# A change to a kernel

A Trainium2 kernel in raw Bass. Each change is traced through the code before it is run; then its result is given, and at the end why.

## The inputs

From the reference program:

~~~python
kernel_name = 'mk_seq_postln_d1_jaxref_r4_309a5f'
~~~

The reference program's inputs, by name, type and shape:

~~~text
L0_attn_x: float32 [8, 512, 256]
L0_attn_in_proj_w: float32 [512, 256]
L0_attn_in_proj_b: float32 [512]
L0_attn_conv_w: float32 [256, 1, 4]
L0_attn_conv_b: float32 [256]
L0_attn_bc_w: float32 [32, 256]
L0_attn_bc_b: float32 [32]
L0_attn_dt_w: float32 [256, 256]
L0_attn_dt_b: float32 [256]
L0_attn_A_log: float32 [256, 16]
L0_attn_D: float32 [256]
L0_attn_out_w: float32 [256, 256]
L0_attn_out_b: float32 [256]
L0_attn_ln_g: float32 [256]
L0_attn_ln_b: float32 [256]
L0_ffn_router_weight: float32 [8, 256]
L0_ffn_router_bias: float32 [8]
L0_ffn_gate_up_proj: float32 [8, 1024, 256]
L0_ffn_gate_up_proj_bias: float32 [8, 1024]
L0_ffn_down_proj: float32 [8, 256, 512]
L0_ffn_down_proj_bias: float32 [8, 256]
~~~

## The kernel

This version passes the check below. Parts that the changes do not touch are left out, as marked.

~~~python
from contextlib import ExitStack
import numpy as np
import concourse.bass as bass
from concourse import mybir
F32 = mybir.dt.float32
F32R = mybir.dt.float32r
BF16 = mybir.dt.bfloat16
U32 = mybir.dt.uint32
I32 = mybir.dt.int32
ALU = mybir.AluOpType
ACT = mybir.ActivationFunctionType
AX = mybir.AxisListType
P = 128
SEQS, LEN, D = 8, 512, 256
TOKENS = SEQS * LEN
STATE, TAPS = 16, 4
HALVES = D // P
CHPG = P // STATE
GROUPS = D // CHPG
SLOTS = STATE
TT = LEN // P
EPS = 1e-5
E, TOPK, INNER = 8, 4, 512
ALPHA, LIMIT = 1.702, 7.0
TOP = ALPHA * LIMIT / (1.0 + float(np.exp(-ALPHA * LIMIT)))
TILE = 512
SUBS = TILE // P
ROW = 272
COL_TOKEN, COL_WEIGHT = D, D + 1
QUEUE = TOKENS + TILE
CH = INNER // P
KD = D // P
W_GU, W_D, W_B = KD * 2 * INNER, CH * D, 2 * CH + D
W_ALL = W_GU + W_D + W_B
class Seq:
    def __init__(self, half, off):
        self.off, self.half = off, half
        self.n = 2 * half + off
        self.p = off % 2
        self.use = half + off // 2
    def at(self, d):
        return Seq(self.half, self.off + d)
class Round:
# ... lines 44 to 52 left out
        self.last = like == Round.LAST
# ... lines 54 to 58 left out
    def block(self, name):
        start = sum(len(Round(Seq(0, i), i).blocks()) for i in range(Round.FIRST, self.like))
        k = start + self.blocks().index(name)
        return k % 2, k // 2 + 1
ROUNDS = [Round(Seq(0, i), i) for i in range(Round.FIRST, Round.LAST + 1)]
def constants():
    p = np.arange(P)
    col = np.arange(P)
    c = {}
    c["pick"] = (p[:, None] < STATE) & (col[None, :] == CHPG * p[:, None] + CHPG - 1)
    c["b_or_c"] = p[:, None] // STATE == np.arange(2)[None, :]
    c["ident"] = p[:, None] == col[None, :]
    c["before"] = p[:, None] < col[None, :]
    c["ones"] = np.ones((P, P))
    e = np.arange(E)
    c["lower"] = np.broadcast_to(e[None, :] < e[:, None], (P, E, E))
# ... lines 75 to 81 stand in the diff
EARLY, EARLY_SEQS = 6, 5
assert EARLY_SEQS * LEN * TOPK - E * (TILE - 1) > (EARLY - 1) * TILE
TILES = TOKENS * TOPK // TILE + E
PLANNED = TILES + 2
CONSTANTS = constants()
class Steps:
# ... lines 88 to 93 left out
    def step(self, ins):
        self.k += 1
        k = self.k
        ins.then_inc(self.sem, 1)
        yield
        self.eng.wait_ge(self.sem, self.base + k)
# ... lines 100 to 102 left out
        for c in list(chains):
            if next(c, "end") == "end":
                chains.remove(c)
NW = 2 * D + D + D + 2 * STATE
# ... lines 107 to 113 stand in the diff
def build(nc, ctx, ins, out):
    def sem(name):
        return ctx.enter_context(nc.semaphore(name))
    def sb(name, *shape, dt=F32, at=ctx):
        return at.enter_context(nc.sbuf_tensor(name, [P, *shape], dt))
    def part(tensor, at, *shape):
        n = int(np.prod(shape))
        letters = "abc"[:len(shape)]
        text = f"p ({' '.join(letters)}) -> p {' '.join(letters)}"
        return tensor[:, at:at + n].rearrange(text, **dict(zip(letters, shape)))
    def ps(name, cols, at=ctx):
        return at.enter_context(nc.psum_tensor(name, [P, cols], F32))
    queues = nc.dram_tensor("queues", [E * QUEUE + TILE, ROW], F32).ap()
    total = nc.dram_tensor("total", [TOKENS + TILE, D], F32).ap()
    bc_rows = nc.dram_tensor("bc_rows", [2, STATE, 2, LEN], F32).ap()
# ... lines 129 to 133 left out
    small = sb("small", sum(int(np.prod(shape)) for _, *shape in SMALL))
    at, small_parts = 0, {}
    for name, *shape in SMALL:
        small_parts[name] = part(small, at, *shape)
        at += int(np.prod(shape))
    (ident, raw_rate, b_bc, b_or_c, b_in, b_conv, b_dt, skip, tap, wr, lower, upper, slot, c_queue, c_spill, token,
     ln_g, ln_b, b_router) = small_parts.values()
    FIRST_COLS = sum(int(np.prod(shape)) for _, *shape in FIRST_SMALL)
    scrap = sb("scrap", 3)
    neg_half = sb("neg_half", TT)
    expert_i = sb("expert_i", PLANNED, dt=I32)
    row_i = sb("row_i", PLANNED, dt=I32)
    base_i = sb("base_i", E, dt=I32)
    pairs_i = sb("pairs_i", 1, dt=I32)
# ... lines 148 to 150 left out
    first_rows = sb("first_rows", SUBS, ROW)
    rows = [sb(f"rows{i}", TT, ROW) for i in range(2)]
    pad = sb("pad", SUBS, ROW)
    expo = sb("expo", HALVES, LEN)
    rest = sb("rest", HALVES, LEN)
# ... lines 156 to 158 left out
    top = sb("top", TT)
    ex = sb("ex", TT, E)
    den = sb("den", 2, TT)
    place = sb("place", TT, E)
# ... lines 163 to 168 stand in the diff
    share = [sb(f"share{i}", SUBS) for i in range(2)]
    one = ctx.enter_context(ExitStack())
    IN, DT_, OUT, BC = 0, 2 * D, 3 * D, 4 * D
    taps = sb("taps", HALVES * TAPS, P, at=one)
    set_up = sb("set_up", 2 * P + D, at=one)
    c_before, ones_f, b_out = set_up[:, 0:P], set_up[:, P:2 * P], set_up[:, 2 * P:2 * P + D]
    reorder = sb("reorder", P, at=one)
    table = sb("table", 1, at=one)
    rate_t = sb("rate_t", HALVES, P, at=one)
    rate = sb("scan_rate", HALVES, STATE, at=one)
    skip_w = sb("skip_w", HALVES, P, at=one)
    A = KD * LEN
    xt = part(first_raw, 0, KD, LEN)
    xpad = part(first_raw, 2 * A, HALVES, TAPS - 1 + LEN)
    relu = part(first_raw, A, HALVES, LEN)
    xc = [sb(f"xc{i}", HALVES, LEN, at=one) for i in range(2)]
    sg = [sb(f"sg{i}", HALVES, LEN, at=one) for i in range(2)]
    RING, AHEAD = 4, 6
    SKEW = 14
    bc = [part(tile, SKEW, 2, 2, LEN).bitcast(F32) for tile in (first_wh, first_wl)]
    bc += [part(sb(f"bc{i}", 4 * LEN + 16, at=one), SKEW, 2, 2, LEN) for i in range(2, RING)]
    bc_out = sb("bc_out", LEN, at=one)
    b_bc2 = sb("b_bc2", 1, at=one)
    b_rest = sb("b_rest", D, at=one)
    b_part = sb("b_part", D, dt=BF16, at=one)
    dt = [sb(f"dt{i}", HALVES, LEN, at=one) for i in range(2)]
    decay = [sb(f"decay{i}", 2, LEN, at=one) for i in range(AHEAD)]
    state = [sb(f"state{i}", 2, LEN, at=one) for i in range(4)]
    read = sb("read", 4, 2, LEN, at=one)
    w = sb("w", KD, NW, at=one)
    before = sb("before", P, dt=BF16, at=one)
# ... lines 200 to 206 stand in the diff
    squares = sb("squares", TT, D, dt=BF16, at=one)
    neg_mean = sb("neg_mean", 2, TT, at=one)
    neg_16th = sb("neg_16th", 2, TT, at=one)
    norm_c = sb("norm_c", 3, TT, at=one)
    rstd = sb("rstd", 2, TT, at=one)
    x1t = sb("x1t", KD, LEN, at=one)
    logp = x1t
    cmp = sb("cmp", TT, E, E, at=one)
    last_stats = sb("last_stats", TT, 6, at=one)
    last_mv = sb("last_mv", 2, TT, 2, at=one)
    last_neg = sb("last_neg", 2, TT, at=one)
    pone = ctx.enter_context(ExitStack())
    p_bank = [ps(f"p_bank{i}", 512, at=pone) for i in range(2)]
    p_u = ps("p_u", HALVES * LEN, at=pone)
    p_bu = ps("p_bu", 2 * LEN, at=pone)
    p_y = [ps(f"p_y{i}", LEN, at=pone) for i in range(2)]
# ... lines 223 to 235 left out
    s_normed1, s_scaled, s_x1 = (sem(n) for n in ("s_normed1", "s_scaled", "s_x1"))
    s_offset, s_t, s_less = sem("s_offset"), sem("s_t"), sem("s_less")
    s_route, s_rexp, s_chosen, s_index = (sem(n) for n in ("s_route", "s_rexp", "s_chosen", "s_index"))
    s_last_stats, s_last_mv, s_last_eps, s_last_rstd, s_last_z = (
        sem(n) for n in ("s_last_stats", "s_last_mv", "s_last_eps", "s_last_rstd", "s_last_z"))
    s_table = sem("s_table")
    s_scrap = sem("s_scrap")
    s_left = sem("s_left")
# ... lines 244 to 250 stand in the diff
    first_loads.append((small[:, 0:FIRST_COLS], ins["small"][:, 0:FIRST_COLS]))
    loads = [(w[:, k, DT_:NW], ins["weights"][k, :, DT_:NW]) for k in range(KD)]
    loads += [(reorder[:, :], ins["pick"]), (small[:, FIRST_COLS:], ins["small"][:, FIRST_COLS:]),
              (set_up[:, :], ins["set_up"])]
    FIRST_SETUP, SETUP = 16 * len(first_loads), 16 * len(loads)
    def after(eng, s, n):
        if not isinstance(n, int) or n > 0:
# ... lines 258 to 264 left out
    def of_state(t, which):
        return row_of(t, which).unsqueeze(1).broadcast_to([P, HALVES, LEN])
    def halves_done(s, t):
        return HALVES * (SLOTS * s.n + t + 1)
    def flat(ap):
        return ap.rearrange("p a b -> p (a b)")
    def full(eng, r, name):
        bank, n = r.block(name)
        eng.wait_ge(bank_full[bank], n)
        return p_bank[bank], bank_read[bank]
    c_tile, past = part(flat(expo[:, :, :]), 0, PLANNED, E), part(flat(expo[:, :, :]), PLANNED * E, 2, PLANNED, E)
# ... lines 276 to 280 left out
    one.close()
# ... lines 282 to 323 left out
    def make_padding(dve):
        dve.memset(pad[:, :, :], 0.0).then_inc(s_ends, 1)
        dve.wait_ge(s_ends, 1)
        dve.tensor_copy(pad[:, :, COL_TOKEN].bitcast(I32), c_spill[:, :]).then_inc(s_ends, 1)
# ... lines 328 to 376 left out
    def copy_weights(act, t, part):
# ... lines 378 to 382 left out
        at = slice(part * GU // 2, (part + 1) * GU // 2) if part < 2 else slice(GU, NWE)
        act.activation(wh[t.p][:, at], raw_w[t.p][:, at], ACT.Copy).then_inc(s_wh, 1)
    def rest_of_weights(dve, t, part):
        dve.wait_ge(s_wh, 3 * t.n + 1 + part)
# ... lines 387 to 390 left out
        at = slice(part * GU // 2, (part + 1) * GU // 2) if part < 2 else slice(GU, NWE)
        last = dve.tensor_tensor(wl[t.p][:, at], raw_w[t.p][:, at], wh[t.p][:, at].bitcast(F32), ALU.subtract)
        if part > 0:
            last.then_inc(s_wl, 1)
    def transpose_tile(pe, t):
        pe.wait_ge(s_rows[t.p], 16 * (t.use + 1))
        after(pe, s_xl, KD * t.n)
        for k in range(KD):
            for a in range(SUBS):
                mm = pe.transpose(p_x[k][:, a * P:(a + 1) * P], xq[t.p][:, a, k * P:(k + 1) * P], ident[:, :])
            mm.then_inc(s_tr, 1)
    AHEAD_OF_LOOP = CH
    def up_projection(pe, t, i):
# ... lines 404 to 408 left out
        for to, at in ((p_g[i % 2], i * P), (p_up[i % 2], INNER + i * P)):
            for k in range(KD):
                c = k * 2 * INNER + at
                for m, (w, v) in enumerate(((wh, xh), (wh, xl), (wl, xh))):
                    mm = pe.matmul(to[:, :], w[t.p][:, c:c + P], v[t.p][:, k, :],
                                   start=(k == 0 and m == 0), stop=(k == KD - 1 and m == 2))
        mm.then_inc(s_gu, 1)
# ... lines 416 to 434 left out
    def copy_product(act, t, i):
# ... lines 436 to 438 left out
        act.activation(ah[:, i, :], a_v[i % 2][:, :], ACT.Copy).then_inc(s_ah, 1)
    def copy_tile(act, t, k):
# ... lines 441 to 443 left out
        act.activation(xh[t.p][:, k, :], p_x[k][:, :], ACT.Copy).then_inc(s_xh, 1)
# ... lines 445 to 452 left out
    def copy_tokens(dve, t):
# ... lines 454 to 456 left out
        dve.tensor_copy(tokens_of(t)[:, :], xq[t.p][:, :, COL_TOKEN].bitcast(I32)).then_inc(s_tok, 1)
    def copy_share(act, t, expert):
        act.wait_ge(s_rows[t.p], 16 * (t.use + 1))
        act.activation(share[t.p][:, :], xq[t.p][:, :, bass.ds(expert + COL_WEIGHT, 1)].rearrange("p a b -> p (a b)"),
                       ACT.Copy).then_inc(s_share, 1)
# ... lines 462 to 479 left out
    def write_spare_rows(sp):
        sp.dma_start(queues[E * QUEUE:, :].rearrange("(p a) c -> p a c", a=SUBS), pad[:, :, :]).then_inc(s_pad, 16)
        sp.dma_start(total[TOKENS:, :].rearrange("(p a) d -> p a d", a=SUBS), pad[:, :, 0:D]).then_inc(s_spare, 16)
    def write_ends(sp, some):
        for e in some:
            row = sp.value_load(base_i[0:1, e:e + 1], min_val=e * QUEUE, max_val=e * QUEUE + TOKENS)
            sp.dma_start(queues[bass.ds(row, TILE), :].rearrange("(p a) c -> p a c", a=SUBS), pad[:, :, :]).then_inc(s_pad, 16)
    def pe_stage1(pe):
# ... lines 488 to 491 left out
        def order_rate():
            pe.wait_ge(s_const, SETUP)
            for h in range(HALVES):
                mm = pe.transpose(p_y[h][0:STATE, 0:P], raw_rate[:, STATE * h:STATE * (h + 1)], ident[:, :])
            mm.then_inc(s_order, 1)
        def place_rate():
            pe.wait_ge(s_set_act, 1)
            for h in range(HALVES):
                for a in reversed(range(CHPG)):
                    shift = CHPG - 1 - a
                    mm = pe.matmul(p_u[0:P - shift, STATE * h:STATE * (h + 1)], reorder[0:STATE, shift:P],
                                   rate_t[0:STATE, h, STATE * a:STATE * (a + 1)], start=(a == CHPG - 1), stop=(a == 0),
                                   skip_group_check=True)
            mm.then_inc(s_order, 1)
# ... lines 506 to 509 left out
        def product(out, weight, rhs, stop=True):
            for k in range(KD):
                mm = pe.matmul(out, weight(k), rhs(k), start=(k == 0), stop=(k == KD - 1 and stop))
# ... lines 513 to 520 left out
        def convolve(r, h, some):
# ... lines 522 to 528 left out
            for j in some:
                mm = pe.matmul(p_bank[b][:, :], taps[:, TAPS * h + j, :], xpad[:, h, j:j + LEN],
                               start=(j == 0), stop=(j == TAPS - 1))
            if TAPS - 1 in some:
                mm.then_inc(bank_full[b], 1)
# ... lines 534 to 538 left out
        def sum_states(s, t):
            n = SLOTS * s.n + t
            if t == 0:
                after(pe, s_y, s.n)
                for h in range(HALVES):
                    pe.matmul(p_y[h][:, :], skip_w[:, h, :], xc[s.p][:, h, :], start=True, stop=False)
            pe.wait_ge(s_read, n + 1)
            for h in range(HALVES):
                mm = pe.matmul(p_y[h][:, :], ident[:, :], read[:, t % 4, h, :], start=False, stop=(t == SLOTS - 1))
            mm.then_inc(s_added, 1)
        def project_out(r, b):
# ... lines 550 to 553 left out
            for i in range(2):
# ... lines 555 to 560 left out
                mm = pe.matmul(to, ident[:, :], x[:, 2 * b + i, :], start=False, stop=True)
            mm.then_inc(done, 1)
        def transpose_rows(r, k):
            bank, done = block(r, f"tr{k}")
# ... lines 565 to 571 stand in the diff
            for k in range(KD):
                src, n = r.block(f"tr{k}")
                pe.wait_ge(bank_read[src], n)
            for t in range(TT):
                for k in range(KD):
                    mm = pe.matmul(bank[:, t * E:(t + 1) * E], x1t[:, k, t * P:(t + 1) * P], wr[:, k, :],
                                   start=(k == 0), stop=(k == KD - 1))
            mm.then_inc(done, 1)
        def count(r):
            bank, done = block(r, "cnt")
            pe.wait_ge(s_chosen, r.s.at(-2).n + 1)
            pe.matmul(bank[:, 0:(TT + 1) * E], before[:, :], flat(chosen[:, :, :]), start=True, stop=False,
                      skip_group_check=True)
            for t in range(TT):
                n = TT - t
                mm = pe.matmul(bank[:, (t + 1) * E:(TT + 1) * E], ones[:, :],
                               chosen[:, t:t + 1, :].broadcast_to([P, n, E]), start=False, stop=(t == TT - 1),
                               skip_group_check=True)
            mm.then_inc(done, 1)
        for r in ROUNDS:
            for t in range(SLOTS):
# ... lines 593 to 623 left out
                if r.a and t in (5, 6):
                    half = TAPS // 2 * (t - 5)
# ... lines 626 to 640 left out
    def act_stage1(act):
# ... lines 642 to 652 left out
        def rate_exp():
            act.wait_ge(s_order, 2)
            act.activation(flat(rate[:, :, :]), p_u[:, 0:GROUPS], ACT.Exp).then_inc(s_set_act, 1)
# ... lines 656 to 668 left out
        def silu(r):
# ... lines 670 to 673 left out
            if r.like == Round.FIRST:
                act.activation(table[:, :], table[:, :], ACT.Copy).then_inc(s_silu, 1)
            else:
                act.activation(flat(xc[s.p][:, :, :]), flat(xc[s.p][:, :, :]), ACT.Silu).then_inc(s_silu, 1)
        def silu_gate(r):
# ... lines 679 to 682 left out
            act.activation(flat(sg[s.p][:, :, :]), flat(sg[s.p][:, :, :]), ACT.Silu).then_inc(s_sg, 1)
# ... lines 684 to 689 left out
        def softplus_exp(r):
# ... lines 691 to 693 left out
            act.activation(flat(expo[:, :, :]), flat(expo[:, :, :]), ACT.Exp, scale=-1.0).then_inc(s_exp, 1)
            store_bc(r)
            act.wait_ge(s_exp, s.n + 1)
            act.activation(flat(rest[:, :, :]), flat(expo[:, :, :]), ACT.Identity, bias=1.0).then_inc(s_t, 1)
            if r.like > Round.FIRST:
                act.wait_ge(s_t, s.n + 1)
                act.activation(flat(rest[:, :, :]), flat(rest[:, :, :]), ACT.Identity, bias=1.0, scale=-1.0).then_inc(s_less, 1)
        def softplus_log(r):
            if r.d:
                full(act, r, "rt")
            act.activation(flat(logp[:, :, :]), flat(expo[:, :, :]), ACT.Ln, bias=1.0).then_inc(s_log, 1)
# ... lines 705 to 713 left out
        def decays(s, t):
# ... lines 715 to 717 left out
            for h in range(HALVES):
                act.activation(decay[(SLOTS * s.n + t) % AHEAD][:, h, 1:LEN], dt[s.p][:, h, 1:LEN], ACT.Exp, scale=rate[:, h, t:t + 1])\
                   .then_inc(s_decay, 1)
        def load_x(r):
            s = r.s
            after(act, s_residual, s.n)
            act.dma_start(x[:, :, :], ins["x"][bass.ds(s.n, 1), :, :].rearrange("s (t p) d -> (s p) t d", p=P))\
               .then_inc(s_x, 16)
        def start_total(r):
# ... lines 727 to 733 stand in the diff
                t = 2 * b + i
                last = act.activation(z[:, t, :], bank[:, i * D:(i + 1) * D], ACT.Copy, accum_out=row_sum[:, 0, t:t + 1])
            last.then_inc(done, 1)
        def variance(r, which):
# ... lines 738 to 744 left out
            act.activation(neg_16th[:, which, :], row_sum[:, which, :], ACT.Copy, scale=-1.0 / (16 * D))
            act.activation(neg_mean[:, which, :], row_sum[:, which, :], ACT.Copy, scale=-1.0 / D).then_inc(s_mean, 1)
# ... lines 747 to 751 left out
        def apply_norm(s, which, to, done):
            act.wait_ge(s_rstd, 2 * s.n + which + 1)
            for t in range(TT):
                last = act.activation(to[:, t, 0:D], z[:, t, :], ACT.Identity, bias=neg_mean[:, which, t:t + 1],
                                      scale=rstd[:, which, t:t + 1])
            last.then_inc(done, 1)
# ... lines 758 to 764 stand in the diff
            act.activation(x1t[:, k, :], bank[:, :], ACT.Copy).then_inc(done, 1)
        def router_exp(r):
            s = r.s.at(-2)
            act.wait_ge(s_rexp, 2 * s.n + 1)
            act.activation(flat(ex[:, :, :]), flat(ex[:, :, :]), ACT.Exp).then_inc(s_rexp, 1)
        DECAYS = {0: (2,), 1: (3,), 2: (4, 5), 3: (6,), 4: (7, 8), 5: (9, 10), 6: (11,), 9: (12,), 10: (13,),
                  12: (14,), 13: (15,)}
        for r in ROUNDS:
            for t in range(SLOTS):
# ... lines 774 to 789 left out
                if r.a and t == 7:
                    store_conv(r, 1)
                    silu(r)
                    if r.b:
                        silu_gate(ROUNDS[ROUNDS.index(r) - 1])
# ... lines 795 to 798 left out
                if r.b and not r.a and t == 7:
                    silu_gate(ROUNDS[ROUNDS.index(r) - 1])
# ... lines 801 to 858 left out
    def dve_setup(dve):
# ... lines 860 to 862 left out
        for i in range(HALVES * TAPS):
            dve.tensor_scalar(taps[:, i, :], ident[:, :], tap[:, i // TAPS, i % TAPS:i % TAPS + 1], None, ALU.mult)
# ... lines 865 to 867 left out
        steps = Steps(dve, s_raw, 0, 10)
        steps.then(dve.tensor_tensor(b_bc[:, :], b_bc[:, :], b_or_c[:, :], ALU.mult))
        dve.tensor_reduce(b_bc2[:, :], b_bc[:, :], AX.X, ALU.add).then_inc(s_set_dve, 1)
        dve.wait_ge(s_const, SETUP)
        steps.then(dve.tensor_tensor(b_rest[:, :], b_out[:, :], ln_b[:, :], ALU.subtract))
        steps.then(dve.memset(b_parts[:, :], 0.0))
        for i in range(3):
# ... lines 875 to 877 left out
            steps.then(dve.scalar_tensor_tensor(b_parts[:, :], b_part[:, :], ident[:, i:i + 1], b_parts[:, :],
                                                ALU.mult, ALU.add))
    def dve_setup_rest(dve):
# ... lines 881 to 885 left out
        dve.tensor_copy(before[:, :], c_before)
        dve.tensor_copy(ones[:, :], ones_f)
        dve.memset(scrap[:, 2:3], 0.0).then_inc(s_left, 1)
# ... lines 889 to 894 stand in the diff
        for i in range(AHEAD):
            last = dve.memset(decay[i][:, :, 0:1], 0.0)
        last.then_inc(s_set_dve, 1)
# ... lines 898 to 900 left out
    def dve_stage1(dve):
        dve_setup(dve)
        def softplus_rest(r):
            s = r.s.at(1)
            dve.wait_ge(s_t, s.n + 1)
            dve.scalar_tensor_tensor(flat(rest[:, :, :]), flat(rest[:, :, :]), -1.0, flat(expo[:, :, :]),
                                     ALU.add, ALU.subtract).then_inc(s_rest, 1)
        def add_log(r):
            s = r.s.at(1)
            dve.wait_ge(s_log, s.n + 1)
            dve.tensor_tensor(flat(relu[:, :, :]), flat(relu[:, :, :]), flat(logp[:, :, :]), ALU.add).then_inc(s_sum, 1)
        def scan_inputs(r):
# ... lines 913 to 915 left out
            dve.tensor_tensor(flat(dt[s.p][:, :, :]), flat(relu[:, :, :]), flat(rest[:, :, :]),
                              ALU.subtract if r.like == Round.FIRST else ALU.add).then_inc(s_dt, 1)
        def drive(r):
# ... lines 919 to 922 left out
            dve.tensor_tensor(p_u[:, :], flat(dt[s.p][:, :, :]), flat(xc[s.p][:, :, :]), ALU.mult).then_inc(s_u, 1)
# ... lines 924 to 931 left out
        def scan(s, t, h):
# ... lines 933 to 936 left out
            dve.tensor_tensor_scan(state[t % 4][:, h, :], decay[(SLOTS * s.n + t) % AHEAD][:, h, :], p_bu[:, h * LEN:(h + 1) * LEN],
                                   0.0, ALU.mult, ALU.add).then_inc(s_state, 1)
# ... lines 939 to 945 left out
        def residual(r):
            s = r.s.at(-1)
            dve.wait_ge(s_scaled, s.n + 1)
            for t in range(TT):
                last = dve.scalar_tensor_tensor(z[:, t, :], z[:, t, :], 1.0, x[:, t, :], ALU.mult, ALU.add,
                                                accum_out=row_sum[:, 1, t:t + 1])
            last.then_inc(s_residual, 1)
        def last_moments(which, source):
# ... lines 954 to 961 left out
            dve.tensor_scalar(last_mv[:, which, :, 1], last_mv[:, which, :, 1], EPS, None, ALU.add)
            dve.tensor_scalar(last_neg[:, which, :], last_mv[:, which, :, 0], -1.0, None, ALU.mult).then_inc(s_last_eps, 1)
            dve.wait_ge(s_last_eps, which + 1)
        def last_norm1(r):
# ... lines 966 to 969 left out
            for t in range(TT):
                last = dve.scalar_tensor_tensor(z[:, t, :], projected(t), last_neg[:, 0, t:t + 1], ln_g[:, :],
                                                ALU.add, ALU.mult)
# ... lines 973 to 978 left out
            for t in range(TT):
                last = dve.scalar_tensor_tensor(z[:, t, :], z[:, t, :], rstd[:, 0, t:t + 1], x[:, t, :], ALU.mult, ALU.add)
            last.then_inc(s_last_z, 1)
        def last_norm2(r):
# ... lines 983 to 992 stand in the diff
            s = r.s.at(-2)
            bank, done = full(dve, r, "rt")
            dve.tensor_tensor(lg[:, :, :], bank[:, 0:TT * E].rearrange("p (t e) -> p t e", e=E),
                              b_router[:, :].unsqueeze(1).broadcast_to([P, TT, E]), ALU.add).then_inc(done, 1)
# ... lines 997 to 1000 left out
            yield from steps.step(dve.tensor_tensor(cmp[:, :, :, :], other, own, ALU.subtract))
            dve.tensor_reduce(top[:, :], lg[:, :, :], AX.X, ALU.max)
            yield from steps.step(dve.tensor_tensor(cmp[:, :, :, :], cmp[:, :, :, :],
                                                    lower[:, :, :].unsqueeze(1).broadcast_to([P, TT, E, E]), ALU.is_gt))
            yield from steps.step(dve.tensor_reduce(rank[:, :, :], cmp[:, :, :, :], AX.X, ALU.add))
            dve.tensor_scalar(chosen[:, 0:TT, :], rank[:, :, :], float(TOPK), None, ALU.is_lt).then_inc(s_chosen, 1)
            dve.tensor_tensor(ex[:, :, :], lg[:, :, :], top[:, :].unsqueeze(2).broadcast_to([P, TT, E]), ALU.subtract)\
               .then_inc(s_rexp, 1)
        def weigh_experts(r, steps):
            s = r.s.at(-2)
            dve.wait_ge(s_rexp, 2 * s.n + 2)
            dve.wait_ge(s_chosen, s.n + 1)
# ... lines 1013 to 1022 stand in the diff
                                         base[:, :].unsqueeze(1).broadcast_to([P, TT, E]), ALU.add))
            dve.tensor_tensor(base[:, :], base[:, :], bank[:, TT * E:(TT + 1) * E], ALU.add).then_inc(done, 1)
        def places(r, steps):
            s = r.s.at(-2)
            yield from steps.step(dve.tensor_tensor(spot[:, :, :, :], rank[:, :, :].unsqueeze(2).broadcast_to([P, TT, TOPK, E]),
                                         slot[:, :, :].unsqueeze(1).broadcast_to([P, TT, TOPK, E]), ALU.is_equal))
            yield from steps.step(dve.tensor_tensor(spot[:, :, :, :], spot[:, :, :, :],
                                         place[:, :, :].unsqueeze(2).broadcast_to([P, TT, TOPK, E]), ALU.mult))
            yield from steps.step(dve.tensor_reduce(spot_sum[:, :, :], spot[:, :, :, :], AX.X, ALU.add))
# ... lines 1032 to 1034 left out
        for r in ROUNDS:
            for t in range(SLOTS):
# ... lines 1037 to 1039 left out
                if r.b:
                    for h in range(HALVES):
# ... lines 1042 to 1047 left out
                if r.d and t == 2:
                    route_steps = Steps(dve, s_route, r.s.at(-2).n, ROUTE_STEPS)
# ... lines 1050 to 1073 left out
                    for i in (2, 3):
                        clip_up(dve, early, i)
                        product_of_chunk(dve, early, i)
                    rest_of_product(dve, early, 2)
# ... lines 1078 to 1084 stand in the diff
                if r.a and r.b and t == 13:
                    add_log(r)
                if r.a and t == 13:
                    scan_inputs(r)
# ... lines 1089 to 1094 left out
                if r.b:
                    for h in range(HALVES):
                        scan(r.s, t, h)
        return plan_steps
    def pool_stage1(pool):
# ... lines 1100 to 1105 left out
        def softplus_rest(r):
            s = r.s.at(1)
            pool.wait_ge(s_less, s.n)
            pool.tensor_tensor(rest[:, :, :], rest[:, :, :], expo[:, :, :], ALU.add).then_inc(s_rest, 1)
        def power(s, which):
            pool.wait_ge(s_var, 2 * s.n + which + 1)
            pool.tensor_tensor(rstd[:, which, :], var[:, which, :], norm_c[:, 2, :], ALU.add).then_inc(s_eps, 1)
            pool.wait_ge(s_eps, 2 * s.n + which + 1)
            pool.tensor_tensor(rstd[:, which, :], rstd[:, which, :], neg_half[:, :], ALU.pow).then_inc(s_pow, 1)
            pool.wait_ge(s_pow, 2 * s.n + which + 1)
            pool.tensor_tensor(neg_mean[:, which, :], neg_mean[:, which, :], rstd[:, which, :], ALU.mult)\
                .then_inc(s_rstd, 1)
        def last_power(which):
            pool.wait_ge(s_last_eps, which + 1)
            pool.tensor_tensor(rstd[:, which, :], last_mv[:, which, :, 1], neg_half[:, :], ALU.pow).then_inc(s_last_rstd, 1)
        def scale(r):
            s = r.s.at(-1)
            pool.wait_ge(s_normed1, s.n + 1)
            pool.tensor_tensor(z[:, :, :], z[:, :, :], ln_g[:, :].unsqueeze(1).broadcast_to([P, TT, D]), ALU.mult)\
                .then_inc(s_scaled, 1)
        def add_offset(r):
            s = r.s.at(-1)
            pool.wait_ge(s_x, 16 * (s.n + 1))
            pool.tensor_tensor(x[:, :, :], x[:, :, :], ln_b[:, :].unsqueeze(1).broadcast_to([P, TT, D]), ALU.add)\
                .then_inc(s_offset, 1)
        def scatter(s, some):
            if 0 in some:
                pool.wait_ge(s_index, s.n + 1)
# ... lines 1134 to 1145 stand in the diff
            pool.wait_ge(s_bu, halves_done(r.s, t))
            if r.d and t == 2:
                pool.wait_ge(s_rexp, 2 * r.s.at(-2).n + 1)
            if r.like == SEQS - 1 and t == 2:
# ... lines 1150 to 1158 stand in the diff
        def release_rows(r):
            s = r.s.at(-3)
            pool.wait_ge(s_scat[s.p], 16 * TT * TOPK * (s.use + 1))
            pool.wait_ge(s_total[s.p], 16 * (s.use + 1))
            pool.wait_ge(s_left, s.n + 1)
            pool.tensor_tensor(scrap[:, 2:3], neg_half[:, 0:1], neg_half[:, 0:1], ALU.mult).then_inc(s_left, 1)
        for r in ROUNDS:
            for t in range(SLOTS):
                scatters = NEXT_TO_LAST if r.like == SEQS - 1 else SCATTERS
                if r.d and r.b and t in scatters:
                    scatter(r.s.at(-2), scatters[t])
                if r.like == SEQS and t in LAST_SCATTERS:
# ... lines 1171 to 1176 stand in the diff
                    read_state(r.s.at(-1), SLOTS - 1)
                if t > 0 and r.b:
# ... lines 1179 to 1189 stand in the diff
                if r.like == SEQS and t == 0:
                    scatter(r.s.at(-3), range(7, 14))
                    last_power(0)
                    scatter(r.s.at(-3), range(14, TT * TOPK))
                    last_power(1)
                if r.c and r.b and t == 6:
# ... lines 1196 to 1203 stand in the diff
            scatter(ROUNDS[-1].s.at(-2), range(TT * TOPK // 2, TT * TOPK))
        return scatter_rest
    def sp_stage1(sp):
        def load_sequence(r):
# ... lines 1208 to 1211 left out
            sp.dma_start(xt[:, :, :], ins["x_t"][bass.ds(s.n, 1), :, :].rearrange("s (k p) l -> (s p) k l", p=P))\
# ... lines 1213 to 1219 left out
        def replicate(s, pair):
# ... lines 1221 to 1224 left out
            sp.dma_start(bc[pair % RING][:, :, :, :], rows_of.unsqueeze(0).broadcast_to([P, 2, 2, LEN]))\
# ... lines 1226 to 1257 left out
    def pe_stage2(pe):
        ends = []
        def down_projection(t, i):
# ... lines 1261 to 1271 left out
            for a in range(SUBS):
                to = p_o[a // 2][:, (a % 2) * D:(a % 2 + 1) * D]
                for m, (v, w) in enumerate(((ah, wh), (ah, wl), (al, wh))):
                    mm = pe.matmul(to, v[:, i, a * P:(a + 1) * P], w[t.p][:, c:c + D],
                                   start=(i == 0 and a % 2 == 0 and m == 0), stop=(i == CH - 1 and m == 2),
                                   skip_group_check=True)
            mm.then_inc(s_down, 1)
# ... lines 1279 to 1291 left out
    def act_stage2(act):
        ends = []
        def weigh_output(t):
            act.wait_ge(s_share, t.n + 1)
            for a in range(SUBS):
                if a % 2 == 0:
                    act.wait_ge(s_o, 2 * t.n + a // 2 + 1)
                last = act.activation(output_of(t)[:, a, :], output_of(t)[:, a, :], ACT.Copy, scale=share[t.p][:, a:a + 1])
            last.then_inc(s_scaled_o, 1)
        for t in tiles(act, ends):
            later = has_earlier(t)
            if later:
                expert = act.value_load(expert_i[0:1, bass.ds(t.n, 1)], min_val=0, max_val=E - 1)
            for i in range(CH):
                if later:
                    copy_product(act, t.at(-1) if i == 0 else t, (i - 1) % CH)
                if later or i >= AHEAD_OF_LOOP:
                    read_gate(act, t, i)
                    read_up(act, t, i)
                if i == 0 and later:
                    copy_share(act, t, expert)
                if i == 0 and later:
                    copy_weights(act, t.at(1), 0)
                if i == 1 and later:
# ... lines 1316 to 1322 stand in the diff
        end = Seq(ends[0], 1)
        copy_product(act, end, CH - 1)
        weigh_output(end)
    def dve_stage2(dve, plan_steps):
        ends = []
        plan = plan_rest(dve, plan_steps)
        def read_output(t):
            for b in range(2):
                if b == 0:
                    dve.wait_ge(s_down, CH * (t.n + 1))
                dve.scalar_tensor_tensor(output_of(t)[:, 2 * b:2 * b + 2, :], p_o[b][:, :].rearrange("p (a d) -> p a d", d=D),
                                         1.0 / ALPHA, b_down[t.p][:, :].unsqueeze(1).broadcast_to([P, 2, D]),
                                         ALU.mult, ALU.add).then_inc(s_o, 1)
        for t in tiles(dve, ends):
            later = has_earlier(t)
            for i in range(CH):
                if later:
                    clip_up(dve, t, i)
                    product_of_chunk(dve, t, i)
                if isinstance(t.half, int):
                    for _ in range(4):
                        next(plan, None)
                if i == 0 and later:
                    rest_of_weights(dve, t, 2)
                if i == 1 and later:
                    read_output(t.at(-1))
                if i == 1 and later:
                    for k in range(KD):
                        rest_of_tile(dve, t.at(1), k)
                if i == 2 and later:
                    copy_tokens(dve, t)
                if i == 2 and later:
# ... lines 1355 to 1362 left out
    def pool_stage2(pool, scatter_rest):
        ends = []
        def add_output(t):
# ... lines 1366 to 1372 left out
            for a in range(SUBS):
                pool.indirect_dma_start(total, bass.IndirectOffsetOnAxis(ap=tokens_of(t)[:, a:a + 1], axis=0),
                                        output_of(t)[:, a, :], None, compute_op=ALU.add).then_inc(s_add[t.p], 16)
        pool.wait_ge(s_scrap, SEQS)
        pool.wait_ge(s_spare, 16)
        for i in range(2):
            pool.wait_ge(s_total[i], 16 * (SEQS // 2))
        for t in tiles(pool, ends):
            if has_earlier(t):
                add_output(t.at(-1))
            if isinstance(t.half, int) and t.n == 1:
                scatter_rest()
        add_output(Seq(ends[0], 1))
    def sp_stage2(sp):
# ... lines 1387 to 1390 left out
        def scattered(seqs):
            for i in range(2):
                sp.wait_ge(s_scat[i], 16 * TT * TOPK * ((seqs + 1 - i) // 2))
        bank, n = ROUNDS[SEQS - 1].block("in3")
# ... lines 1395 to 1403 left out
        for t in tiles(sp, ends):
            if isinstance(t.half, int) and t.n == EARLY - 1:
                sp.wait_ge(s_tables, 2)
                load_weights(sp, t.at(1))
                scattered(SEQS)
                sp.wait_ge(s_pad, 16 * (E + 1))
# ... lines 1410 to 1416 stand in the diff
    stage2_ends = []
    with nc.Block() as block:
        @block.tensor
# ... lines 1420 to 1490 left out
def kernel(**inputs):
# ... lines 1492 to 1497 left out
    def rows(v):
        return np.ascontiguousarray(np.broadcast_to(v, (P, v.size)))
    small = {
# ... lines 1501 to 1507 left out
        "b_bc": np.ascontiguousarray(np.tile(i["bc_b"].reshape(2, STATE), (1, CHPG)).T),
# ... lines 1509 to 1528 left out
    ins = {k: nc.dram_tensor(f"in_{k}", a.shape, mybir.dt.from_np(a.dtype), kind="ExternalInput").ap()
# ... lines 1530 to 1534 left out
~~~

## The check

Each version is built for the chip and then run in the instruction-level simulator with its race detector on. The run must end, and the outputs must be finite and agree with the reference within bounds. A version can fail by a data race, a semaphore race, a deadlock, NaN or inf, wrong values, a read of memory that it has not written, or a refusal by the build. The simulator fills memory that was never written with NaN and refuses most reads of bytes that still belong to an earlier tile. The race detector takes semaphore waits and drains, with what follows from them, as order. Queue order serves between TensorE's matmuls and transposes, except in the row-tile case below; on another engine it does not order a compute instruction's write after an earlier compute instruction's read, whatever the distance. It also counts as data races, when nothing orders them, two engines on one PSUM bank and 32-partition quadrant, reads included; two matmuls from different row tiles of one tiling mode into one bank and quadrant; and two Pool instructions in which different Q7 cores both read or both write the same 16 partitions, the cores being counted from each operand's start partition. A wait on an engine's compute instruction covers its earlier compute instructions. Most reads of SBUF or PSUM bytes last written under another tensor's name are refused, padding included.

## Change 1, to the kernel above

~~~diff
--- before.py
+++ after.py
@@ -75,7 +75,7 @@
     c["upper"] = np.broadcast_to(e[None, :] > e[:, None], (P, E, E))
     c["slot"] = np.broadcast_to(np.arange(TOPK)[:, None], (P, TOPK, E))
     c["queue"] = np.broadcast_to(e * QUEUE, (P, E))
-    c["token"] = p[:, None] + P * np.arange(TT)[None, :]
+    c["token"] = p[:, None] + P * np.arange(SEQS * TT)[None, :]
     c["spill"] = TOKENS + SUBS * p[:, None] + np.arange(SUBS)[None, :]
     c["tile"] = np.broadcast_to(np.arange(PLANNED)[:, None], (P, PLANNED, E))
     return {k: np.ascontiguousarray(np.broadcast_to(v, v.shape), dtype=np.float32).reshape(P, -1) for k, v in c.items()}
@@ -107,7 +107,7 @@
 FIRST_SMALL = (("ident", P), ("rate", GROUPS), ("b_bc", 2), ("b_or_c", 2), ("b_in", 4), ("b_conv", HALVES),
                ("b_dt", HALVES), ("skip", HALVES), ("taps", HALVES, TAPS))
 SMALL = FIRST_SMALL + (("wr", KD, E), ("lower", E, E), ("upper", E, E), ("slot", TOPK, E), ("queue", E),
-                       ("spill", SUBS), ("token", TT), ("ln_g", D), ("ln_b", D), ("b_router", E))
+                       ("spill", SUBS), ("token", SEQS * TT), ("ln_g", D), ("ln_b", D), ("b_router", E))
 def program(nc, ins, out):
     with ExitStack() as ctx:
         build(nc, ctx, ins, out)
@@ -163,6 +163,9 @@
     spot = sb("spot", TT, TOPK, E)
     spot_sum = sb("spot_sum", TT, TOPK)
     index = [sb(f"index{i}", TT * TOPK, dt=U32) for i in range(2)]
+    last_index = sb("last_index", TT * TOPK, dt=U32)
+    def index_of(s):
+        return last_index if s.n == SEQS - 1 else index[s.p]
     used_i = sb("used_i", E, dt=I32)
     first_tok = [sb(f"first_tok{i}", SUBS, dt=U32) for i in range(2)]
     tok = [sb(f"tok{i}", SUBS, dt=U32) for i in range(2)]
@@ -200,7 +203,11 @@
     ones = sb("ones", P, dt=BF16, at=one)
     b_parts = sb("b_parts", D, dt=BF16, at=one)
     x = sb("x", TT, D, at=one)
-    y = sb("y", HALVES, LEN, at=one)
+    y_or_rows = sb("y", TT * ROW, at=one)
+    y = part(y_or_rows, 0, HALVES, LEN)
+    last_rows = part(y_or_rows, 0, TT, ROW)
+    def rows_of_seq(s):
+        return last_rows if s.n == SEQS - 1 else rows[s.p]
     z = sb("z", TT, D, at=one)
     row_sum = sb("row_sum", 2, TT, at=one)
     var = sb("var", 2, TT, at=one)
@@ -244,7 +251,7 @@
     s_scat = [sem(f"s_scat{i}") for i in range(2)]
     s_total = [sem(f"s_total{i}") for i in range(2)]
     s_residual = sem("s_residual")
-    ROUTE_STEPS = 12
+    ROUTE_STEPS = 10
     SMALLEST = 2.0 ** -126
     WARM = 12
     first_loads = [(w[:, k, 0:DT_], ins["weights"][k, :, 0:DT_]) for k in range(KD)]
@@ -565,7 +572,7 @@
             s = r.s.at(-2)
             pe.wait_ge(s_x1, s.n + 1)
             for t in range(TT):
-                mm = pe.transpose(bank[:, t * P:(t + 1) * P], rows[s.p][:, t, k * P:(k + 1) * P], ident[:, :])
+                mm = pe.transpose(bank[:, t * P:(t + 1) * P], rows_of_seq(s)[:, t, k * P:(k + 1) * P], ident[:, :])
             mm.then_inc(done, 1)
         def route(r):
             bank, done = block(r, "rt")
@@ -727,7 +734,7 @@
             s = r.s.at(-1)
             act.wait_ge(s_x1, s.n + 1)
             act.dma_start(total_rows[bass.ds(s.n, 1), :, :, :].rearrange("s p t d -> (s p) t d"),
-                          rows[s.p][:, :, 0:D]).then_inc(s_total[s.p], 16)
+                          rows_of_seq(s)[:, :, 0:D]).then_inc(s_total[s.p], 16)
         def take_out(r, b):
             bank, done = full(act, r, f"o{b}")
             for i in range(2):
@@ -758,7 +765,8 @@
         def second_norm(r):
             s = r.s.at(-1)
             after(act, s_left, s.n)
-            apply_norm(s, 1, rows[s.p], s_x1)
+            act.activation(rows_of_seq(s)[:, :, COL_TOKEN].bitcast(I32), token[:, TT * s.n:TT * (s.n + 1)], ACT.Copy)
+            apply_norm(s, 1, rows_of_seq(s), s_x1)
         def store_x1t(r, k):
             bank, done = full(act, r, f"tr{k}")
             act.wait_ge(s_sum, SEQS if not r.a else r.s.n + 1)
@@ -889,6 +897,7 @@
         dve.memset(chosen[:, :, :], 0.0)
         for h in range(HALVES):
             dve.tensor_scalar(skip_w[:, h, :], ident[:, :], skip[:, h:h + 1], None, ALU.mult)
+        dve.memset(y_or_rows[:, HALVES * LEN:], 0.0)
         for h in range(2):
             last = dve.memset(rows[h][:, :, :], 0.0)
         last.then_inc(s_set_dve, 1)
@@ -983,10 +992,10 @@
             s = r.s.at(-1)
             dve.wait_ge(s_last_z, 1)
             last_moments(1, lambda t: z[:, t, :])
-            dve.wait_ge(s_left, s.n)
+            dve.tensor_copy(rows_of_seq(s)[:, :, COL_TOKEN].bitcast(I32), token[:, TT * s.n:TT * (s.n + 1)])
             dve.wait_ge(s_last_rstd, 2)
             for t in range(TT):
-                last = dve.tensor_scalar(rows[s.p][:, t, 0:D], z[:, t, :], last_neg[:, 1, t:t + 1], rstd[:, 1, t:t + 1],
+                last = dve.tensor_scalar(rows_of_seq(s)[:, t, 0:D], z[:, t, :], last_neg[:, 1, t:t + 1], rstd[:, 1, t:t + 1],
                                          ALU.add, ALU.mult)
             last.then_inc(s_x1, 1)
         def rank_experts(r, steps):
@@ -1013,10 +1022,8 @@
             yield from steps.step(dve.tensor_tensor(ex[:, :, :], ex[:, :, :], chosen[:, 0:TT, :], ALU.mult))
             yield from steps.step(dve.tensor_reduce(den[:, 0, :], ex[:, :, :], AX.X, ALU.add))
             yield from steps.step(dve.reciprocal(den[:, 1, :], den[:, 0, :]))
-            dve.tensor_tensor(rows[s.p][:, :, COL_WEIGHT:COL_WEIGHT + E], ex[:, :, :],
+            dve.tensor_tensor(rows_of_seq(s)[:, :, COL_WEIGHT:COL_WEIGHT + E], ex[:, :, :],
                               den[:, 1, :].unsqueeze(2).broadcast_to([P, TT, E]), ALU.mult)
-            yield from steps.step(dve.tensor_copy(rows[s.p][:, :, COL_TOKEN].bitcast(I32), token[:, :]))
-            yield from steps.step(dve.tensor_scalar(token[:, :], token[:, :], float(LEN), None, ALU.add))
         def take_counts(r, steps):
             bank, done = full(dve, r, "cnt")
             steps.then(dve.tensor_tensor(place[:, :, :], bank[:, 0:TT * E].rearrange("p (t e) -> p t e", e=E),
@@ -1078,7 +1085,7 @@
                 if r.d and t == 6:
                     weave(weigh_experts(r, route_steps), places(r, route_steps))
                     assert route_steps.k == ROUTE_STEPS
-                    dve.tensor_copy(index[r.s.at(-2).p][:, :], flat(spot_sum[:, :, :])).then_inc(s_index, 1)
+                    dve.tensor_copy(index_of(r.s.at(-2))[:, :], flat(spot_sum[:, :, :])).then_inc(s_index, 1)
                 if r.like == Round.FIRST and t == 10:
                     softplus_rest(r)
                     add_log(r)
@@ -1134,12 +1141,11 @@
                 after(pool, s_scrap, s.n)
                 pool.tensor_tensor(scrap[:, 1:2], neg_half[:, 0:1], neg_half[:, 0:1], ALU.mult).then_inc(s_scrap, 1)
             for i in some:
-                pool.indirect_dma_start(queues, bass.IndirectOffsetOnAxis(ap=index[s.p][:, i:i + 1], axis=0),
-                                        rows[s.p][:, i // TOPK, :], None).then_inc(s_scat[s.p], 16)
-        BEHIND_READ = (0,)
-        SCATTERS = {9: (1, 2), 10: (3,), 13: (4,)}
-        BEHIND_DRIVE = (5, 6)
-        NEXT_TO_LAST = {9: (1, 2), 10: (3,), 11: (4, 5), 12: (6,)}
+                pool.indirect_dma_start(queues, bass.IndirectOffsetOnAxis(ap=index_of(s)[:, i:i + 1], axis=0),
+                                        rows_of_seq(s)[:, i // TOPK, :], None).then_inc(s_scat[s.p], 16)
+        SCATTERS = {8: (0, 1, 2), 10: (3,), 12: (4, 5)}
+        BEHIND_DRIVE = (6,)
+        NEXT_TO_LAST = {8: (0, 1, 2), 10: (3,), 11: (4, 5), 12: (6,)}
         LAST_SCATTERS = {13: range(TT * TOPK)}
         LATE_SCATTERS = {2: (7, 8, 9), 3: (10,), 4: (11, 12), 5: (13,), 6: (14, 15)}
         def while_scanning(r, t):
@@ -1150,9 +1156,9 @@
                 pool.wait_ge(s_tables, 1)
             if r.d and t == 6:
                 pool.wait_ge(s_index, r.s.at(-2).n + 1)
-            if r.c and t == 9:
+            if r.c and t == 8:
                 pool.wait_ge(s_residual, r.s.at(-1).n + 1)
-            if r.a and t == 13:
+            if r.a and t == 12:
                 pool.wait_ge(s_dt, r.s.at(1).n + 1)
             if r.a and t == 15:
                 pool.wait_ge(s_u, r.s.at(1).n + 1)
@@ -1171,6 +1177,8 @@
                     scatter(r.s.at(-2), LAST_SCATTERS[t])
                 if r.e and r.b and t in LATE_SCATTERS:
                     scatter(r.s.at(-3), LATE_SCATTERS[t])
+                if r.c and r.b and t == 12:
+                    power(r.s.at(-1), 1)
                 if r.b:
                     while_scanning(r, t)
                 if t == 0 and r.c:
@@ -1179,11 +1187,9 @@
                     read_state(r.s, t - 1)
                 if r.a and r.b and t == 10:
                     softplus_rest(r)
-                if r.d and r.b and t == 8:
-                    scatter(r.s.at(-2), BEHIND_READ)
                 if r.d and r.a and t == SLOTS - 1:
                     scatter(r.s.at(-2), BEHIND_DRIVE)
-                if r.e and not r.last and t == 9:
+                if r.e and r.b and t == 9:
                     release_rows(r)
                 if r.c and t == 0:
                     add_offset(r)
@@ -1196,8 +1202,6 @@
                     power(r.s.at(-1), 0)
                 if r.c and r.b and t == 7:
                     scale(r)
-                if r.c and r.b and t == 12:
-                    power(r.s.at(-1), 1)
             if r.last:
                 scatter(r.s.at(-2), range(TT * TOPK // 2))
         def scatter_rest():
@@ -1316,7 +1320,6 @@
                     for k in range(KD):
                         copy_tile(act, t.at(1), k)
                     copy_weights(act, t.at(1), 1)
-                if i == 2 and later:
                     weigh_output(t.at(-1))
                 if i == 3:
                     copy_weights(act, t.at(1), 2)
@@ -1410,7 +1413,7 @@
                 load_rows(sp, t.at(1))
             elif has_earlier(t):
                 load(t.at(1))
-            if isinstance(t.half, int) and t.n == 3:
+            if isinstance(t.half, int) and t.n == 4:
                 sp.wait_ge(s_ends, 3)
                 write_ends(sp, range(E))
         return ends[0]
~~~

### Trace

1. Hunks in order.
- `c["token"]` becomes [128, 32], and `SMALL` follows, so `small` grows by 28 fp32 columns.
- `last_index` is added in `ctx` (16 U32); `index_of` picks it for sequence 7.
- `y` grows from 1024 to 1088 fp32 in `one`, and `last_rows` views it as 4 x 272. `rows_of_seq` picks it for sequence 7.
- `ROUTE_STEPS` goes from 12 to 10.
- PE transposes, the ACT store to `total`, `second_norm`, `last_norm2`, the DVE weights and the Pool scatter use the selectors.
- ACT (sequences 0 to 6) or DVE (7) writes the token column; the two DVE token steps and `wait_ge(s_left, s.n)` go.
- DVE zeroes `y_or_rows[:, 1024:]`.
- Scatter tables change, two Pool waits move one step earlier, `power(…, 1)` moves ahead of `while_scanning`, and `release_rows` runs only with `r.b`.
- ACT `weigh_output` moves from `i == 2` to `i == 1`; SP `write_ends` moves from tile 3 to tile 4.

2. Token values. `p + 128*j`, j from 0 to 31, sliced `TT*s.n:TT*(s.n+1)`. Sequence 0 gives p, p+128, p+256, p+384. Sequence 3 starts at p+1536 = p + 3*512. Sequence 7 ends at p+3968. These equal the old running column that added `LEN` each round. All are below 2^24 and exact in fp32.

3. Legality of the ACT write. `act.activation(...COL_TOKEN].bitcast(I32), token[...], ACT.Copy)` is SBUF to SBUF, [128, 4] to [128, 4], output step 272 words, 4-byte aligned. ScalarE computes in fp32, and the output dtype is int32, as in the removed DVE copy. No PSUM narrow write is involved. Legal.

4. Who orders that ACT write? For s=0, `after(act, s_left, 0)` emits no wait. Could it meet `dve.memset(rows[h])` or the load of `small`? `power(…,1)` needs `s_var`, so ACT's `variance(r, 1)` must stand before `second_norm` on ACT, or the kernel would hang already. That variance uses `row_sum[:, 1, :]`, which DVE's `residual` produces. DVE issued the setup, with its `s_const` wait and memset, earlier, and a wait on a DVE instruction covers its earlier ones. Ordered, though the wait line inside `variance` is left out.

5. Reuse of `rows`. `release_rows` in rounds 3 to 7 releases sequences 0 to 4. With the setup increment, `s_left` reaches 1 + 5 = 6. Writers: s=1 needs 1 (setup), s=2 needs 2 (release of 0), s=6 in round 7 needs 6 (release of 4). Sequence 7 would need 7, but it has its own buffer and its wait was removed. Release of 4 at round 7, t=9 needs all 16 scatters of sequence 4. The tables give 0,1,2 / 3 / 4,5 and 6 in round 6, then `LATE_SCATTERS` 7 to 15 at t=2..6 of round 7. That is 16, all issued before t=9.

6. Sequence tails. Round 7 issues 0 to 6 of sequence 5 by `NEXT_TO_LAST`; round 8 issues 7 to 15. `LAST_SCATTERS` covers sequence 6. The last round issues 0 to 7 of sequence 7 and `scatter_rest` 8 to 15. Each sequence has index 0 exactly once, so `s_scrap` still reaches 8, which `pool_stage2` awaits.

7. Semaphore race from the dropped release of 5? Sequence 7 now scatters on `s_scat[1]` while sequence 5 may be in flight. A wait for 768 on `s_scat[1]` would be ambiguous. The printed waits are in `release_rows` (now only sequences 1 and 3 on that semaphore) and `scattered(seqs)`. `scattered(SEQS)` waits for 1024, the full total. A call with 5 would ask 512 of `s_scat[1]`, settled by the release of sequence 3 in round 6. `s_total[1]` is finally awaited at 64, also full.

8. `y` under `last_rows`. Are y's readers done when DVE writes tokens? `last_norm2` waits `s_last_z`, after `last_norm1` read the projected output of sequence 7. PE's products from `y` precede that output. No later sequence uses y.
The zeroed tail is row 3, columns 208 to 271. Columns 266 to 271 of rows 0 to 2 keep old finite y data, written under name "y". Nothing printed uses them: the highest share column is 257 + 7 = 264. No unwritten read.

9. Order of token and weights for the scatter. Sequence 7: the token copy precedes the normalisation on DVE, whose last write increments `s_x1`. The weights precede `tensor_copy(index_of(...)).then_inc(s_index, 1)` on DVE, and `scatter` waits `s_index` when 0 is in `some`. That covers both. For 0 to 6, `s_x1` leads to PE, routing, DVE and `s_index`. Two yields left `weigh_experts`, so 12 - 2 = 10 agrees with the assert. `spot_sum` still has its own step before the index copy.

10. Does an earlier Pool wait close a cycle? At t=8 Pool has issued `read_state` up to 6, and `scale` at t=7. DVE needs `state[t % 4]` freed: scan 10 needs read 6. So `residual` can be reached if it stands by DVE t=10. At t=12 Pool has read up to 10, so scan 14 is allowed; `scan_inputs` at DVE t=13 comes before scan 13 and needs at most read 8. `softplus_rest` ran at t=10. `power(…,1)` now precedes the `s_dt` wait, so ACT's `second_norm` cannot be held behind it. Decay 15 needs scan 9. The exact PE and ACT positions are left out, but the state ring leaves slack.

11. Stage 2. `weigh_output(t-1)` at ACT i=1 waits DVE `read_output(t-1)` at DVE i=1. ACT has already issued product copies (t-1, 3) and (t, 0), and gate/up reads for 0 and 1. PE may proceed through `up_projection` 3 with two gate banks, so the final down projection of t-1 is not blocked by ACT. No cycle shows. `write_ends` at tile 4 precedes the `s_pad` wait at tile 5. Tiles 0 to 5 are full by the assertion 5*512*4 - 8*511 = 6152 > 2560, so the delay is harmless.

12. `last_rows` lives in `one`, closed before stage 2, yet `scatter_rest` uses it at stage-2 tile 1. Does stage 2 lie over it? Bytes in `one` before `y`: taps to skip_w about 8836; xc and sg 16384; the bc pair 16512; bc_out to b_part 3588; dt 8192; decay 24576; state and read 32768; w 8448; before/ones/b_parts 1024; x 4096. That is about 124424, unpadded. The stage-2 allocations are left out. A second weight set of some 38 KB, split tiles and products of about 33 KB and chunk, row and output buffers of about 30 KB suggest near 100 KB, which ends below `y`. No printed line shows an overlap.

13. Space. Growth is 112 + 64 + 256 = 432 bytes. Printed tensors and plausible sizes for the hidden ones come to some 210000 of about 212,800, but the exact total cannot be formed, so it proves no refusal.

14. Weighing. No certain fault was found. The riskiest new access is the late scatter out of `last_rows` in the closed region. What closes it is the placement `y_or_rows = sb("y", TT * ROW, at=one)` behind about 124 KB; the rest is in hidden allocations. Tight SBUF comes next, then hidden Pool/ACT positions. The forecast is that the version passes.

Verdict before the run: it passes the check (chance of passing: 70 in 100).

### Result

The version passed the check.

## Why change 1 passed

A near version failed with a data race:

~~~text
RaceCondition: Single-core race (core 0)
WRITE(index1) without proper synchronization with prior op READ(index1) that updates s_scat1 to 528, but this WRITE only waited on s_scat1 >= 512.
Prior Instruction I-7430 :  PL DMACopy out=[dt.float32@queues_set:[[272, 37376], [1, 272]]] in=[dt.float32@rows1_set:[[1088, 128], [1, 272]], dt.uint32@index1_set:[[16, 128], [1, 1]], R[Pool_last_index_7428]] queue=qPoolDynamic mode=Copy oob_is_err=True cce_op=AluOpType.bypass single_packet=False ant_dge_precooked=False  update:S[s_scat1]+=16
[cut]
~~~

From that version to this one:

~~~diff
--- before.py
+++ after.py
@@ -164,4 +164,7 @@
     spot_sum = sb("spot_sum", TT, TOPK)
     index = [sb(f"index{i}", TT * TOPK, dt=U32) for i in range(2)]
+    last_index = sb("last_index", TT * TOPK, dt=U32)
+    def index_of(s):
+        return last_index if s.n == SEQS - 1 else index[s.p]
     used_i = sb("used_i", E, dt=I32)
     first_tok = [sb(f"first_tok{i}", SUBS, dt=U32) for i in range(2)]
@@ -1083,5 +1086,5 @@
                     weave(weigh_experts(r, route_steps), places(r, route_steps))
                     assert route_steps.k == ROUTE_STEPS
-                    dve.tensor_copy(index[r.s.at(-2).p][:, :], flat(spot_sum[:, :, :])).then_inc(s_index, 1)
+                    dve.tensor_copy(index_of(r.s.at(-2))[:, :], flat(spot_sum[:, :, :])).then_inc(s_index, 1)
                 if r.like == Round.FIRST and t == 10:
                     softplus_rest(r)
@@ -1139,5 +1142,5 @@
                 pool.tensor_tensor(scrap[:, 1:2], neg_half[:, 0:1], neg_half[:, 0:1], ALU.mult).then_inc(s_scrap, 1)
             for i in some:
-                pool.indirect_dma_start(queues, bass.IndirectOffsetOnAxis(ap=index[s.p][:, i:i + 1], axis=0),
+                pool.indirect_dma_start(queues, bass.IndirectOffsetOnAxis(ap=index_of(s)[:, i:i + 1], axis=0),
                                         rows_of_seq(s)[:, i // TOPK, :], None).then_inc(s_scat[s.p], 16)
         SCATTERS = {8: (0, 1, 2), 10: (3,), 12: (4, 5)}
~~~

The easiest place to break was `index[1]`. Sequence 7 uses it after sequence 5, and the change removes what ordered the two: `release_rows` for sequence 5 in the round after the last scan, and DVE's `dve.wait_ge(s_left, s.n)`, which for sequence 7 meant 7.

One sequence adds 16·4·4 = 256 to its `s_scat`. Sequences 1 and 3 bring `s_scat1` to 512; the first scatter of sequence 5 makes it 528. The near version's message says just that: I-7430 reads `index1` and updates `s_scat1` to 528, while the write had only waited for 512. It already took its rows from `rows_of_seq`, but the copy out of `spot_sum` still went to `index[...p]`.

Here `index_of` gives sequence 7 `last_index`, for both the DVE copy and the Pool scatter, so nothing overwrites what sequence 5's DMAs still read. Sequence 6 reuses `index[0]` only after `after(act, s_left, s.n)` has asked for 6, which the release of sequence 4 supplies.

The rule comes from the message: a DMA's read of its offsets must be waited for before they are overwritten. The Trainium skill agrees that the full completion count is what shows a DMA finished. The near version's fault on a chip is not run.

The trace in hindsight. The forecast was right, but its reasons left out the place that broke the near version. Step 5 closed only the row buffers ("has its own buffer") and step 7 only the semaphore counts; no step asked who still reads `index[1]`, though step 1 listed `last_index`. Step 14 named another access as riskiest.

False: step 8, "Columns 266 to 271". Weights fill 257 to 264, so the old columns are 265 to 271, seven of them; the highest share column, 264, still stays clear.

Steps 4, 10, 11, 12 and 13 rest partly on left-out lines, and step 12's stage-2 sizes are guesses. The pass settles the space, deadlock and `last_rows` overlap doubts for this simulator run.

To carry over. When a change drops the release that ordered the reuse of a double buffer, list every buffer which that release guarded, the offset table of the indirect DMAs as well as the data rows, and check that each has its own copy or another wait.
